# Rework of how the gate product of the first chunk in the last expert layer is shared among engines, with the tensor engine's waits and issue order in `experts1`

A Trainium2 kernel in raw Bass, reviewed for correctness before it was run.

## The reference

~~~python
import numpy as np
import jax
import jax.numpy as jnp
def _softmax(x, axis=-1):
    return jax.nn.softmax(x, axis=axis)
def _gelu(x):
    return jax.nn.gelu(x, approximate=True)
def _silu(x):
    return jax.nn.silu(x)
def _sigmoid(x):
    return jax.nn.sigmoid(x)
def _layernorm(x, axis=-1, eps=1e-05):
    m = jnp.mean(x, axis=axis, keepdims=True)
    v = jnp.var(x, axis=axis, keepdims=True)
    return (x - m) / jnp.sqrt(v + eps)
def _scatter_add(tgt, idx, src, axis=0):
    return tgt.at[idx].add(src)
def _segment_sum(src, seg, n):
    return jax.ops.segment_sum(src, seg, n)
kernel_name = 'mk_xattn_ffn_d2_seqx_r8_725ac4'
def setup_inputs(seed: int=0):
    np.random.seed(seed)
    _w = jnp.asarray
    def _rec_inputs():
        import jax
        import jax.numpy as jnp
        _rk = jax.random.key(seed)
        x = 7.22e-05 + 1 * jax.random.normal(jax.random.fold_in(_rk, 1), (4, 512, 128), jnp.float32)
        _lenS = 512 - jax.random.randint(jax.random.fold_in(_rk, 7), (4,), 0, max(1, 512 // 4) + 1, jnp.int32)
        _lenS2 = 32 - jax.random.randint(jax.random.fold_in(_rk, 8), (4,), 0, max(1, 32 // 4) + 1, jnp.int32)
        _ctx_1024P = jax.random.normal(jax.random.fold_in(_rk, 11), (4, 16, 128), jnp.float32)
        _ctx_1024c = jax.random.dirichlet(jax.random.fold_in(_rk, 511), 0.3 * jnp.ones((16,), jnp.float32), (4, 32))
        _ctx_1024t = jnp.einsum('bsk,bkd->bsd', _ctx_1024c, _ctx_1024P)
        _ctx_1024t = _ctx_1024t * jax.lax.rsqrt(jnp.mean(jnp.square(_ctx_1024t)) + 1e-12) * 0.953939
        ctx_1024 = 4.13588e-05 + 0.999923 * (_ctx_1024t + 0.3 * jax.random.normal(jax.random.fold_in(_rk, 611), (4, 32, 128), jnp.float32))
        _validS = jnp.arange(512)[None, :] < _lenS[:, None]
        _validS2 = jnp.arange(32)[None, :] < _lenS2[:, None]
        _causal = jnp.tril(jnp.ones((512, 512), dtype=bool))
        mask_BxS2_bf0 = jnp.logical_not(jnp.ones((4, 32), dtype=bool))
        return (x, ctx_1024, mask_BxS2_bf0)
    x, ctx_1024, mask_BxS2_bf0 = _rec_inputs()
    def _L0_xattn_setup():
        import jax, jax.numpy as jnp
        import numpy as np
        C = 128
        B, SQ, SKV = (4, 256, 256)
        key = jax.random.key(seed)
        ks = jax.random.split(key, 10)
        s = 1.0 / np.sqrt(C)
        return {'x': jax.random.normal(ks[0], (B, SQ, C), jnp.float32), 'content_embeddings': jax.random.normal(ks[1], (B, SKV, C), jnp.float32), 'Wq': jax.random.normal(ks[2], (C, C), jnp.float32) * s, 'bq': jnp.zeros((C,), jnp.float32), 'Wk': jax.random.normal(ks[3], (C, C), jnp.float32) * s, 'bk': jnp.zeros((C,), jnp.float32), 'Wv': jax.random.normal(ks[4], (C, C), jnp.float32) * s, 'bv': jnp.zeros((C,), jnp.float32), 'Wo': jax.random.normal(ks[5], (C, C), jnp.float32) * s, 'bo': jnp.zeros((C,), jnp.float32)}
    _L0_xattn_all = _L0_xattn_setup()
    _L0_xattn_in = {k: v for k, v in _L0_xattn_all.items() if k in ('Wq', 'bq', 'Wk', 'bk', 'Wv', 'bv', 'Wo', 'bo')}
    del _L0_xattn_all
    def _L0_ffn_setup():
        import jax, jax.numpy as jnp
        import numpy as np
        B, T, E, C, H, G = (2, 256, 8, 128, 256, 16)
        key = jax.random.key(seed)
        ks = jax.random.split(key, 7)
        return {'hidden_states': jax.random.normal(ks[0], (B, T, C), jnp.float32), 'w_red': jax.random.normal(ks[1], (C, G), jnp.float32) * 0.02, 'wg': jax.random.normal(ks[2], (E, G), jnp.float32), 'W1': jax.random.normal(ks[3], (E, C, H), jnp.float32) * 0.02, 'b1': jax.random.normal(ks[4], (E, H), jnp.float32) * 0.02, 'W2': jax.random.normal(ks[5], (E, H, C), jnp.float32) * 0.02, 'b2': jax.random.normal(ks[6], (E, C), jnp.float32) * 0.02}
    _L0_ffn_all = _L0_ffn_setup()
    _L0_ffn_in = {k: v for k, v in _L0_ffn_all.items() if k in ('w_red', 'wg', 'W1', 'b1', 'W2', 'b2')}
    del _L0_ffn_all
    def _L1_xattn_setup():
        import jax, jax.numpy as jnp
        import numpy as np
        DIM = 128
        N_HEAD = 16
        BS, QLEN, KLEN = (4, 256, 256)
        key = jax.random.key(seed)
        ks = jax.random.split(key, 12)
        s = 1.0 / np.sqrt(DIM)
        inp = {'q_in': jax.random.normal(ks[0], (BS, QLEN, DIM), jnp.float32), 'k_in': jax.random.normal(ks[1], (BS, KLEN, DIM), jnp.float32), 'v_in': jax.random.normal(ks[2], (BS, KLEN, DIM), jnp.float32), 'key_padding_mask': jnp.zeros((BS, KLEN), dtype=bool), 'Wq': jax.random.normal(ks[3], (DIM, DIM), jnp.float32) * s, 'bq': jnp.zeros((DIM,), jnp.float32), 'Wk': jax.random.normal(ks[4], (DIM, DIM), jnp.float32) * s, 'bk': jnp.zeros((DIM,), jnp.float32), 'Wv': jax.random.normal(ks[5], (DIM, DIM), jnp.float32) * s, 'bv': jnp.zeros((DIM,), jnp.float32), 'Wo': jax.random.normal(ks[6], (DIM, DIM), jnp.float32) * s, 'bo': jnp.zeros((DIM,), jnp.float32)}
        return inp
    _L1_xattn_all = _L1_xattn_setup()
    _L1_xattn_in = {k: v for k, v in _L1_xattn_all.items() if k in ('Wq', 'bq', 'Wk', 'bk', 'Wv', 'bv', 'Wo', 'bo')}
    del _L1_xattn_all
    def _L1_ffn_setup():
        import jax, jax.numpy as jnp
        import numpy as np
        B, S, H = (1, 256, 128)
        E = 16
        I = 96
        TOPK = 4
        G = 4
        TOPK_G = 2
        SCALE = 2.5
        N_SHARED = 1
        def _route(x, gate_w, gate_bias):
            n = x.shape[0]
            logits = jnp.einsum('nh,eh->ne', x.astype(jnp.float32), gate_w)
            scores = jax.nn.sigmoid(logits)
            sb = scores + gate_bias
            gs = sb.reshape(n, G, E // G)
            group_scores = jnp.sum(jax.lax.top_k(gs, 2)[0], axis=-1)
            _, gidx = jax.lax.top_k(group_scores, TOPK_G)
            gmask = jnp.sum(jax.nn.one_hot(gidx, G, dtype=sb.dtype), axis=1)
            emask = jnp.repeat(gmask, E // G, axis=-1)
            masked = jnp.where(emask > 0, sb, -jnp.inf)
            _, tidx = jax.lax.top_k(masked, TOPK)
            w = jnp.take_along_axis(scores, tidx, axis=1)
            w = w / (jnp.sum(w, axis=-1, keepdims=True) + 1e-20)
            return (tidx, w * SCALE)
        key = jax.random.key(seed)
        ks = jax.random.split(key, 9)
        def rn(k, shape, scale=0.02):
            return jax.random.normal(k, shape, dtype=jnp.float32) * scale
        return dict(hidden_states=jax.random.normal(ks[0], (B, S, H), dtype=jnp.float32), gate_w=rn(ks[1], (E, H)), gate_bias=jax.random.normal(ks[2], (E,), dtype=jnp.float32) * 0.1, w1=rn(ks[3], (E, I, H)), w2=rn(ks[4], (E, H, I)), w3=rn(ks[5], (E, I, H)), ws1=rn(ks[6], (I * N_SHARED, H)), ws2=rn(ks[7], (H, I * N_SHARED)), ws3=rn(ks[8], (I * N_SHARED, H)))
    _L1_ffn_all = _L1_ffn_setup()
    _L1_ffn_in = {k: v for k, v in _L1_ffn_all.items() if k in ('gate_w', 'gate_bias', 'w1', 'w2', 'w3', 'ws1', 'ws2', 'ws3')}
    del _L1_ffn_all
    return {'x': x, 'ctx_1024': ctx_1024, 'mask_BxS2_bf0': mask_BxS2_bf0, 'L0_xattn_Wq': _L0_xattn_in['Wq'], 'L0_xattn_bq': _L0_xattn_in['bq'], 'L0_xattn_Wk': _L0_xattn_in['Wk'], 'L0_xattn_bk': _L0_xattn_in['bk'], 'L0_xattn_Wv': _L0_xattn_in['Wv'], 'L0_xattn_bv': _L0_xattn_in['bv'], 'L0_xattn_Wo': _L0_xattn_in['Wo'], 'L0_xattn_bo': _L0_xattn_in['bo'], 'L0_ffn_w_red': _L0_ffn_in['w_red'], 'L0_ffn_wg': _L0_ffn_in['wg'], 'L0_ffn_W1': _L0_ffn_in['W1'], 'L0_ffn_b1': _L0_ffn_in['b1'], 'L0_ffn_W2': _L0_ffn_in['W2'], 'L0_ffn_b2': _L0_ffn_in['b2'], 'L1_xattn_Wq': _L1_xattn_in['Wq'], 'L1_xattn_bq': _L1_xattn_in['bq'], 'L1_xattn_Wk': _L1_xattn_in['Wk'], 'L1_xattn_bk': _L1_xattn_in['bk'], 'L1_xattn_Wv': _L1_xattn_in['Wv'], 'L1_xattn_bv': _L1_xattn_in['bv'], 'L1_xattn_Wo': _L1_xattn_in['Wo'], 'L1_xattn_bo': _L1_xattn_in['bo'], 'L1_ffn_gate_w': _L1_ffn_in['gate_w'], 'L1_ffn_gate_bias': _L1_ffn_in['gate_bias'], 'L1_ffn_w1': _L1_ffn_in['w1'], 'L1_ffn_w2': _L1_ffn_in['w2'], 'L1_ffn_w3': _L1_ffn_in['w3'], 'L1_ffn_ws1': _L1_ffn_in['ws1'], 'L1_ffn_ws2': _L1_ffn_in['ws2'], 'L1_ffn_ws3': _L1_ffn_in['ws3']}
def reference(x, ctx_1024, mask_BxS2_bf0, L0_xattn_Wq, L0_xattn_bq, L0_xattn_Wk, L0_xattn_bk, L0_xattn_Wv, L0_xattn_bv, L0_xattn_Wo, L0_xattn_bo, L0_ffn_w_red, L0_ffn_wg, L0_ffn_W1, L0_ffn_b1, L0_ffn_W2, L0_ffn_b2, L1_xattn_Wq, L1_xattn_bq, L1_xattn_Wk, L1_xattn_bk, L1_xattn_Wv, L1_xattn_bv, L1_xattn_Wo, L1_xattn_bo, L1_ffn_gate_w, L1_ffn_gate_bias, L1_ffn_w1, L1_ffn_w2, L1_ffn_w3, L1_ffn_ws1, L1_ffn_ws2, L1_ffn_ws3):
    import jax
    import jax.numpy as jnp
    def _L0_xattn_ref(x, content_embeddings, Wq, bq, Wk, bk, Wv, bv, Wo, bo):
        import jax, jax.numpy as jnp
        import numpy as np
        C = 128
        B, SQ, SKV = (4, 256, 256)
        queries = x @ Wq.T + bq
        keys = content_embeddings @ Wk.T + bk
        values = content_embeddings @ Wv.T + bv
        scale = 1.0 / jnp.sqrt(jnp.asarray(C, x.dtype))
        scores = jnp.einsum('bqc,bkc->bqk', queries, keys) * scale
        attn = jax.nn.softmax(scores, axis=-1)
        attended = jnp.einsum('bqk,bkc->bqc', attn, values)
        out = x + attended
        return out @ Wo.T + bo
    def _L0_ffn_ref(hidden_states, w_red, wg, W1, b1, W2, b2):
        import jax, jax.numpy as jnp
        import numpy as np
        B, T, E, C, H, G = (2, 256, 8, 128, 256, 16)
        b, t, c = hidden_states.shape
        x = hidden_states.reshape(-1, c)
        x_red = x @ w_red
        wg_n = wg / jnp.maximum(jnp.linalg.norm(wg, axis=1, keepdims=True), 0.0001)
        logits = x_red @ wg_n.T
        gates = jax.nn.softmax(logits, axis=1)
        scores = jnp.max(gates, axis=1)
        idx = jnp.argmax(gates, axis=1)
        h = jnp.einsum('nc,ech->neh', x, W1) + b1[None]
        h = jnp.take_along_axis(h, idx[:, None, None], axis=1)[:, 0, :]
        h = jax.nn.gelu(h, approximate=False)
        o = jnp.einsum('nh,ehc->nec', h, W2) + b2[None]
        o = jnp.take_along_axis(o, idx[:, None, None], axis=1)[:, 0, :]
        o = o * scores[:, None]
        return o.reshape(b, t, c)
    def _L1_xattn_ref(q_in, k_in, v_in, key_padding_mask, Wq, bq, Wk, bk, Wv, bv, Wo, bo):
        import jax, jax.numpy as jnp
        import numpy as np
        DIM = 128
        N_HEAD = 16
        BS, QLEN, KLEN = (4, 256, 256)
        bs, q_len, _ = q_in.shape
        k_len = k_in.shape[1]
        h = N_HEAD
        d = DIM // h
        q = (q_in @ Wq + bq).reshape(bs, q_len, h, d).transpose(0, 2, 1, 3)
        k = (k_in @ Wk + bk).reshape(bs, k_len, h, d).transpose(0, 2, 1, 3)
        v = (v_in @ Wv + bv).reshape(bs, k_len, h, d).transpose(0, 2, 1, 3)
        score = jnp.einsum('bhqd,bhkd->bhqk', q, k) / jnp.sqrt(jnp.float32(d))
        mask = key_padding_mask[:, None, None, :]
        score = jnp.where(mask, jnp.float32(-1e+30), score)
        attn = jax.nn.softmax(score, axis=-1)
        out = jnp.einsum('bhqk,bhkd->bhqd', attn, v).transpose(0, 2, 1, 3).reshape(bs, q_len, DIM)
        return out @ Wo + bo
    def _L1_ffn_ref(hidden_states, gate_w, gate_bias, w1, w2, w3, ws1, ws2, ws3):
        import jax, jax.numpy as jnp
        import numpy as np
        B, S, H = (1, 256, 128)
        E = 16
        I = 96
        TOPK = 4
        G = 4
        TOPK_G = 2
        SCALE = 2.5
        N_SHARED = 1
        def _route(x, gate_w, gate_bias):
            n = x.shape[0]
            logits = jnp.einsum('nh,eh->ne', x.astype(jnp.float32), gate_w)
            scores = jax.nn.sigmoid(logits)
            sb = scores + gate_bias
            gs = sb.reshape(n, G, E // G)
            group_scores = jnp.sum(jax.lax.top_k(gs, 2)[0], axis=-1)
            _, gidx = jax.lax.top_k(group_scores, TOPK_G)
            gmask = jnp.sum(jax.nn.one_hot(gidx, G, dtype=sb.dtype), axis=1)
            emask = jnp.repeat(gmask, E // G, axis=-1)
            masked = jnp.where(emask > 0, sb, -jnp.inf)
            _, tidx = jax.lax.top_k(masked, TOPK)
            w = jnp.take_along_axis(scores, tidx, axis=1)
            w = w / (jnp.sum(w, axis=-1, keepdims=True) + 1e-20)
            return (tidx, w * SCALE)
        b, s, h = hidden_states.shape
        x = hidden_states.reshape(-1, h)
        tidx, tw = _route(x, gate_w, gate_bias)
        n = x.shape[0]
        combine = jnp.zeros((n, E), x.dtype).at[jnp.arange(n)[:, None], tidx].add(tw)
        g = jnp.einsum('nh,eih->nei', x, w1)
        u = jnp.einsum('nh,eih->nei', x, w3)
        hact = jax.nn.silu(g) * u * combine[:, :, None]
        y = jnp.einsum('nei,ehi->nh', hact, w2)
        shared = jnp.einsum('ni,hi->nh', jax.nn.silu(x @ ws1.T) * (x @ ws3.T), ws2)
        return (y + shared).reshape(b, s, h)
    x = x + _L0_xattn_ref(_layernorm(x, axis=-1), ctx_1024, L0_xattn_Wq, L0_xattn_bq, L0_xattn_Wk, L0_xattn_bk, L0_xattn_Wv, L0_xattn_bv, L0_xattn_Wo, L0_xattn_bo)
    x = x + _L0_ffn_ref(_layernorm(x, axis=-1), L0_ffn_w_red, L0_ffn_wg, L0_ffn_W1, L0_ffn_b1, L0_ffn_W2, L0_ffn_b2)
    x = x + _L1_xattn_ref(_layernorm(x, axis=-1), ctx_1024, ctx_1024, mask_BxS2_bf0, L1_xattn_Wq, L1_xattn_bq, L1_xattn_Wk, L1_xattn_bk, L1_xattn_Wv, L1_xattn_bv, L1_xattn_Wo, L1_xattn_bo)
    x = x + _L1_ffn_ref(_layernorm(x, axis=-1), L1_ffn_gate_w, L1_ffn_gate_bias, L1_ffn_w1, L1_ffn_w2, L1_ffn_w3, L1_ffn_ws1, L1_ffn_ws2, L1_ffn_ws3)
    return x
_drawn_inputs = setup_inputs
def setup_inputs(seed=0):
    import zlib
    import numpy as np
    out = dict(_drawn_inputs(seed))
    spreads = {'L0_xattn_bq': (0.0, 0.379),
     'L0_xattn_bk': (0.0, 0.8),
     'L0_xattn_bv': (0.0, 0.1),
     'L0_xattn_bo': (0.0, 0.1),
     'L1_xattn_bq': (0.0, 0.518),
     'L1_xattn_bk': (0.0, 0.8),
     'L1_xattn_bv': (0.0, 0.1),
     'L1_xattn_bo': (0.0, 0.1)}
    factors = {'L0_ffn_w_red': 8.0,
     'L0_ffn_wg': 8.0,
     'L0_ffn_W1': 8.0,
     'L0_ffn_b1': 8.0,
     'L0_ffn_W2': 8.0,
     'L0_ffn_b2': 8.0,
     'L1_ffn_gate_w': 8.0,
     'L1_ffn_gate_bias': 8.0,
     'L1_ffn_w1': 8.0,
     'L1_ffn_w2': 8.0,
     'L1_ffn_w3': 8.0,
     'L1_ffn_ws1': 8.0,
     'L1_ffn_ws2': 8.0,
     'L1_ffn_ws3': 8.0}
    for name, (base, spread) in spreads.items():
        noise = np.random.default_rng([zlib.crc32(name.encode()), seed]).standard_normal(out[name].shape)
        drawn = base * np.exp(spread * noise) if base else spread * noise
        out[name] = jnp.asarray(drawn.astype(out[name].dtype))
    for name, factor in factors.items():
        out[name] = (out[name] * factor).astype(out[name].dtype)
    return out
~~~

## The kernel before

This version passed the check below.

Parts that the change does not touch are left out, as marked.

~~~python
from contextlib import ExitStack
import concourse.bass as bass
from concourse import mybir
F32 = mybir.dt.float32
F32R = mybir.dt.float32r
BF16 = mybir.dt.bfloat16
U8 = mybir.dt.uint8
ALU = mybir.AluOpType
ACT = mybir.ActivationFunctionType
AX = mybir.AxisListType.X
P = 128
C = 128
B = 4
TPB = 4
NT = B * TPB
CH = TPB * P
KV = 32
H1 = 16
D1 = C // H1
E0 = 8
R0 = 16
G0 = 16
E1 = 16
I1 = 96
R1 = E1 * I1 // P
NG = 4
TOPG = 2
TOPK = 4
SCALE = 2.5
EPS = 1e-5
BIG = 1e30
N1 = R1 + 1
LAG = 2
LAG1 = 3
OUT_BLOCK = 4
CTX_COLS, W_COLS = B * KV, 4 * C
(STATS, NORM, XT, SCORES, EXP0, SOFTMAX, ATTN_T, OUT, NORM2, XT2, LOGITS, EXP0G, GATES, GATES_T, BIAS2) = ITEMS = range(15)
AFTER = {XT: 0, SCORES: 1, EXP0: 2, SOFTMAX: 3, ATTN_T: 5, OUT: 6, NORM2: 7, XT2: 9, LOGITS: 10, EXP0G: 11, GATES: 12,
         GATES_T: 14, BIAS2: 15, STATS: 14, NORM: 15}
LINKS0 = 14
PACK_A = {"ident": P, "ctxT": B * KV, "attn0_w": 4 * C, "cols": 6, "order8": E0, "bo0": C}
PACK_B = {"attn1_w": 4 * C, "b1col": R0, "gate1T": E1, "gbias": E1, "blk": H1, "below": NG * NG, "bo1": C}
def xattn_moe_kernel(nc, a, out):
    with ExitStack() as ctx:
        def sb(name, shape, dt=F32):
            return ctx.enter_context(nc.sbuf_tensor(name, shape, dt))
        def sem(name):
            return ctx.enter_context(nc.semaphore(name))
        bank = [ctx.enter_context(nc.psum_tensor(f"bank{i}", [P, 512], F32)) for i in range(8)]
        x = sb("x", [P, NT, C])
        pack_a = sb("pack_a", [P, sum(PACK_A.values())])
        pack_b = sb("pack_b", [P, sum(PACK_B.values())])
        def part(buf, widths, name):
            at = 0
            for n, w in widths.items():
                if n == name:
                    return buf[:, at:at + w]
                at += w
        ident = part(pack_a, PACK_A, "ident")
        ctxT = part(pack_a, PACK_A, "ctxT")
        attn0_w = part(pack_a, PACK_A, "attn0_w").rearrange("p (w c) -> p w c", w=4)
        cols = part(pack_a, PACK_A, "cols")
        order8 = part(pack_a, PACK_A, "order8")
        bo0 = part(pack_a, PACK_A, "bo0")
        attn1_w = part(pack_b, PACK_B, "attn1_w").rearrange("p (w c) -> p w c", w=4)
# ... lines 66 to 82 left out
        sel0 = sb("sel0", [2 * E0, E0, P], F32R)
        sel1 = sb("sel1", [P, R1, P], F32R)
        xTh = sb("xTh", [C, NT * P], F32R)
        xTl = sb("xTl", [C, NT * P], F32R)
        gT = sb("gT", [P, NT * P], F32R)
        gTs = sb("gTs", [2 * E0, CH])
        kT0 = sb("kT0", [C, B * KV])
# ... lines 90 to 166 left out
        with nc.sbuf_tensor("wf", [C, 2 * (R1 * P + I1)], F32) as wf, nc.sbuf_tensor("w2_0", [P, R0, C], F32) as w2_0:
# ... lines 168 to 286 left out
        def tiles(buf, b):
            return buf[:, bass.ds(b * TPB, TPB)]
        def chunk(buf, b):
            return buf[:, bass.ds(b * CH, CH)]
        def cut(buf, r):
# ... lines 292 to 310 left out
        LATE = {0: "add", 1: "norm", 2: "transpose", 3: "logits", R1: "turn"}
        ROUTE = {4: (0,), 5: (1,), 6: (2,), 7: (3,), 8: (4,), 9: (5,), 10: (6,), 11: (7, 8)}
        REST = range(1, B)
        def gate_bank(r):
            return r % 2 if r < R1 else 6
        def up_bank(r):
            return 2 + r % 2 if r < R1 else 7
        def before(r, c, first):
            if r >= 4:
                return c * N1 + (r - 3)
# ... lines 321 to 343 left out
        def _(act_e):
            act_e.dma_start(rows16[:, :], a["rows16"]).then_inc(s.ld_rows, 16)
            act_e.dma_start(w1f, a["w1"]).then_inc(s.ld_w1, 16)
            act_e.dma_start(sel0f, a["sel0"]).then_inc(s.ld_sel, 16)
            act_e.dma_start(sel1f, a["sel1"]).then_inc(s.ld_sel, 16)
            act_e.dma_start(mask8[:, :], a["mask"].broadcast_to([P, B * KV])).then_inc(s.ld_mask, 16)
            def copy_xT(k, b, n):
                act_e.wait_ge(s.tr_ready[k], b + 1)
                nc.scalar.copy(xT[:, k % 2, :], bank[n][:, :]).then_inc(s.xT_ready[k], 1)
            def round_xT(k, b):
                act_e.wait_ge(s.xT_ready[k], b + 1)
                nc.scalar.copy(chunk(xTh, b), xT[:, k % 2, :]).then_inc(s.xTh_ready[k], 1)
            def item(n, b):
                if n == XT:
# ... lines 358 to 370 left out
                elif n == GATES_T:
                    act_e.wait_ge(s.gT0_mm, b + 1)
                    nc.scalar.copy(gTs[:, :], bank[5][0:2 * E0, :]).then_inc(s.gTs_ready, 1)
                    act_e.wait_ge(s.gTs_ready, b + 1)
                    nc.scalar.copy(chunk(gT, b)[0:2 * E0], gTs[:, :]).then_inc(s.gT0_ready, 1)
            act_e.wait_ge(s.dve_const, 1)
            nc.scalar.activation(warm[:, :], onesb[:, 0:1], ACT.Exp)
# ... lines 378 to 388 left out
            for n in range(SCORES, len(ITEMS)):
# ... lines 390 to 397 left out
                if n == XT2:
                    act_e.wait_ge(s.ld_sel, 32)
                    nc.scalar.copy(sel0[:, :, :], sel0f).then_inc(s.sel_ready, 1)
                    act_e.wait_ge(s.cleared, 2)
                    nc.scalar.copy(sel1[0:2 * E1, :, :], sel1f).then_inc(s.sel_ready, 1)
                if n == EXP0G:
                    for b in range(B):
# ... lines 405 to 450 left out
            for i in range(NT + 4):
# ... lines 452 to 462 left out
                for b in starts(i, LG4):
                    logits1(b)
                if i % 2 == 0 and 1 <= i // 2 <= 5:
                    n = i // 2 - 1
                    if n == 0:
                        act_e.wait_ge(s.o_added, B)
                        act_e.wait_ge(s.gul_ready, 8)
                        act_e.wait_ge(s.ld_w2_1, 32)
                    src, rows, own = w2_piece(n)
                    nc.scalar.copy(w2h[rows, own, :], src).then_inc(s.w2h_ready, 1)
            def turn_copy(b, n):
                act_e.wait_ge(s.gT1_mm, b + 1)
                nc.scalar.copy(chunk(gT, b)[0:2 * E1], bank[n][0:2 * E1, :]).then_inc(s.gT1_ready, 1)
            turn_copy(0, 6)
            def high(r, c, first=False):
                act_e.wait_ge(s.hm_ready1, c * N1 + (r + 1))
                if before(r, c, first) is not None:
                    act_e.wait_ge(s.hm_used1, before(r, c, first))
                m = P if r < R1 else I1
                nc.scalar.copy(hmh_slot(r)[0:m], hm_slot(r)[0:m]).then_inc(s.hmh_ready, 1)
            def copy_out(c):
                act_e.wait_ge(s.hm_used1, c * N1)
                nc.scalar.copy(outT, bank[4][:, :]).then_inc(s.outT_ready, 1)
            def experts1(c, first=False):
                for r in range(N1):
                    m = P if r < R1 else I1
                    if r == LAG1 and not first:
                        copy_out(c)
                    act_e.wait_ge(s.h_ready1, c * N1 + (r + 1))
                    if before(r, c, first) is not None:
                        act_e.wait_ge(s.hm_ready1, before(r, c, first))
                    nc.scalar.activation(act_slot(r)[0:m], bank[gate_bank(r)][0:m, :], ACT.Silu).then_inc(s.act_ready1, 1)
                    if first and r < R1:
                        act_e.wait_ge(s.e_ready1, r + 1)
                        if r >= 2:
                            act_e.wait_ge(s.hm_ready1, r - 1)
                        nc.scalar.copy(gx[:, r % 2, :], bank[5][:, :]).then_inc(s.gx_ready, 1)
                    if r >= 1:
                        high(r - 1, c, first)
                    elif not first:
                        high(N1 - 1, c - 1)
                    if first and LATE.get(r) == "transpose":
                        copy_xT(3, B - 1, 6)
                        round_xT(3, B - 1)
                    if first and LATE.get(r) == "logits":
                        logits1(B - 1)
                if first:
                    for b in REST:
                        turn_copy(b, 6 + (b + 1) % 2)
            experts1(0, first=True)
            with act_e.Fori(1, B) as c:
                experts1(c)
            high(N1 - 1, B - 1)
            copy_out(B)
        @block.gpsimd
        def _(pool):
            n_step = [0]
            def step(ins):
                n_step[0] += 1
                ins.then_inc(s.pool_step, 1)
                pool.wait_ge(s.pool_step, n_step[0])
            def rstd_of(k, b):
                pool.wait_ge(s.ln_var[k], b + 1)
                pool.wait_ge(s.pool_step, 1)
                nc.gpsimd.tensor_scalar(ve[:, k % 2, :], mv[:, k % 2, :, 1], EPS, None, ALU.add).then_inc(s.ln_eps[k], 1)
                pool.wait_ge(s.ln_eps[k], b + 1)
                nc.gpsimd.tensor_tensor(rstd[:, k % 2, :], ve[:, k % 2, :], mhalf[:, 0:TPB], ALU.pow).then_inc(s.ln_rstd[k], 1)
            def low_half(k, b):
                pool.wait_ge(s.xTh_ready[k], b + 1)
                nc.gpsimd.tensor_tensor(chunk(xTl, b), xT[:, k % 2, :], chunk(xTh, b).bitcast(F32),
                                        ALU.subtract).then_inc(s.xTl_ready[k], 1)
            def low_gu(n):
                w, q = divmod(n, 4)
                width = (R1 * P + I1) // 4
                own = slice(q * width, (q + 1) * width)
                pool.wait_ge(s.guh_ready, n + 1)
                nc.gpsimd.tensor_tensor(gu1l[:, w, own], gu1f[:, w, own], gu1h[:, w, own].bitcast(F32),
                                        ALU.subtract).then_inc(s.gul_ready, 1)
            def low_w1(q):
                pool.wait_ge(s.w1h_ready, q + 1)
                nc.gpsimd.tensor_tensor(w1l[:, q * 512:(q + 1) * 512], w1f[:, q * 512:(q + 1) * 512],
                                        w1h[:, q * 512:(q + 1) * 512].bitcast(F32), ALU.subtract).then_inc(s.w1l_ready, 1)
            def block_diagonal(src, dst, b, ready):
                nc.gpsimd.tensor_tensor(dst[:, b, :, :], rows_of(src[:, b * KV:(b + 1) * KV], H1),
                                        over(blk, KV), ALU.mult).then_inc(ready, 1)
            step(nc.gpsimd.memset(mhalf[:, :], -0.5))
            step(nc.gpsimd.memset(R0w[:, :], 0.0))
            step(nc.gpsimd.memset(R1w[:, :], 0.0))
            rstd_of(0, 0)
            nc.gpsimd.memset(gT[:, :].bitcast(F32), 0.0).then_inc(s.cleared, 1)
            nc.gpsimd.memset(sel1[:, :, :].bitcast(F32), 0.0).then_inc(s.cleared, 1)
            pool.wait_ge(s.wgss_ready, 1)
            step(nc.gpsimd.tensor_scalar(wgss[:, :], wgss[:, :], 1e-8, None, ALU.max))
            nc.gpsimd.tensor_tensor(wginv[:, :], wgss[:, :], mhalf[0:E0, 0:1], ALU.pow).then_inc(s.wginv_ready, 1)
            rstd_of(0, 1)
            pool.wait_ge(s.ld_b, 16)
            pool.wait_ge(s.kv_ready, 4)
            for b in range(B):
                block_diagonal(vT1, Vblk, b, s.vblk_ready)
# ... lines 562 to 564 left out
            for q in range(1, 4):
                low_w1(q)
            nc.gpsimd.tensor_copy(R1w[:, 0:E1], gate1T).then_inc(s.r1_ready, 1)
            nc.gpsimd.tensor_scalar(bo16[:, :], bo1, 1.0 / H1, None, ALU.mult).then_inc(s.bo16_ready, 1)
            pool.wait_ge(s.bo16_ready, 1)
            for b in range(B):
                pool.wait_ge(s.v1_copied, b + 1)
                nc.gpsimd.tensor_tensor(V1[:, b, :, :], V1[:, b, :, :],
                                        bo16[:, :].unsqueeze(1).broadcast_to([P, 4, C]), ALU.add).then_inc(s.v1_ready, 1)
                block_diagonal(kT1, Kblk, b, s.kblk_ready)
            for b in range(1, B):
# ... lines 576 to 578 left out
                low_half(1, b)
            pool.wait_ge(s.ld_mask, 16)
            for b in range(B):
                nc.gpsimd.tensor_scalar(maskrow[:, b, :, :], rows_of(mask8[:, b * KV:(b + 1) * KV], H1), -BIG / P, None,
                                        ALU.mult).then_inc(s.mask_ready, 1)
            for b in range(B - 1):
                rstd_of(2, b)
                for n in range(3 * b, min(3 * b + 3, 8)):
                    low_gu(n)
            for i in range(NT + 4):
                if 1 <= i <= NT:
                    t = i - 1
                    pool.wait_ge(s.rz1_ready, t + 1)
                    if t >= 2:
                        pool.wait_ge(s.t1_mm, t - 1)
                    nc.gpsimd.tensor_tensor(an1[:, t % 2, :, :], at1[:, t % 2, :, :], over(rz1[:, t % 2, :], KV),
                                            ALU.mult).then_inc(s.an1_ready, 1)
                if i == LN3:
                    rstd_of(2, B - 1)
                for b in starts(i, ADD):
                    rstd_of(3, b)
                for b in starts(i, T4):
                    low_half(3, b)
                if i % 2 == 0 and 1 <= i // 2 <= 5:
                    n = i // 2 - 1
                    src, rows, own = w2_piece(n)
                    pool.wait_ge(s.w2h_ready, n + 1)
                    nc.gpsimd.tensor_tensor(w2l[rows, own, :], src, w2h[rows, own, :].bitcast(F32),
                                            ALU.subtract).then_inc(s.w2l_ready, 1)
            def low(r, c, first=False):
                pool.wait_ge(s.hmh_ready, c * N1 + (r + 1))
                if before(r, c, first) is not None:
                    pool.wait_ge(s.hm_used1, before(r, c, first))
                m = P if r < R1 else I1
                nc.gpsimd.tensor_tensor(hml_slot(r)[0:m], hm_slot(r)[0:m], hmh_slot(r)[0:m].bitcast(F32),
                                        ALU.subtract).then_inc(s.hml_ready, 1)
            for r in range(R1):
                pool.wait_ge(s.prod_ready1, r + 1)
                pool.wait_ge(s.gx_ready, r + 1)
                if r >= 4:
                    pool.wait_ge(s.hml_ready, r - 3)
                nc.gpsimd.tensor_tensor(hm[:, r % 4, :], act[:, r % 4, :], gx[:, r % 2, :],
                                        ALU.mult).then_inc(s.hm_ready1, 1)
                if LATE.get(r) == "add":
                    rstd_of(3, B - 1)
                if r >= 1:
                    low(r - 1, 0, first=True)
                if LATE.get(r) == "logits":
                    low_half(3, B - 1)
            low(R1 - 1, 0, first=True)
            low(R1, 0, first=True)
            with pool.Fori(1, B) as c:
                for r in range(N1):
                    low(r, c)
        @block.vector
        def _(v):
            n_link = [0]
            def step(ins):
                n_link[0] += 1
                ins.then_inc(s.dve_link, 1)
                v.wait_ge(s.dve_link, n_link[0])
            def statistics(k, b):
                xc = tiles(x, b)
                for j in range(TPB):
                    last = nc.vector.bn_stats(st[:, k % 2, j, :], xc[:, j, :])
                last.then_inc(s.ln_stats[k], 1)
                v.wait_ge(s.ln_stats[k], b + 1)
                for j in range(TPB):
                    last = nc.vector.bn_aggr(mv[:, k % 2, j, :], st[:, k % 2, j, :])
                last.then_inc(s.ln_var[k], 1)
            def normalise(k, b):
                xc = tiles(x, b)
                v.wait_ge(s.ln_rstd[k], b + 1)
                for j in range(TPB):
                    last = nc.vector.tensor_scalar(xn[:, k % 2, j, :], xc[:, j, :], mv[:, k % 2, j, 0:1],
                                                   rstd[:, k % 2, j:j + 1], ALU.subtract, ALU.mult)
                last.then_inc(s.xn_ready[k], 1)
            def add_to_x(b, n, ready, signal):
# ... lines 657 to 664 left out
            def item(n, b):
# ... lines 666 to 677 left out
                elif n == SOFTMAX:
                    v.wait_ge(s.exp0_ready, b + 1)
                    item_step(b, nc.vector.tensor_reduce(z0[:, :], s0[:, :, :], AX, ALU.add))
                    item_step(b, nc.vector.reciprocal(z0[:, :], z0[:, :]))
                    nc.vector.tensor_tensor(attn0[:, :, :], s0[:, :, :], over(z0[:, :], KV), ALU.mult).then_inc(s.attn0_ready, 1)
                elif n == OUT:
                    add_to_x(b, 5, s.out0_mm, s.x1_ready)
# ... lines 685 to 687 left out
                elif n == LOGITS:
# ... lines 689 to 692 left out
                    item_step(b, nc.vector.tensor_tensor(oh0[:, :, :], lg0[:, :, :], over(m0[:, :], E0), ALU.is_equal))
                    item_step(b, nc.vector.tensor_tensor(oh0[:, :, :], oh0[:, :, :], rows_of(order8, TPB), ALU.mult))
                    item_step(b, nc.vector.tensor_reduce(m0[:, :], oh0[:, :, :], AX, ALU.max))
                    item_step(b, nc.vector.tensor_tensor(oh0[:, :, :], oh0[:, :, :], over(m0[:, :], E0), ALU.is_equal))
                elif n == GATES:
                    v.wait_ge(s.ex0_ready, b + 1)
                    item_step(b, nc.vector.tensor_reduce(z0[:, :], lt0[:, :, :], AX, ALU.add))
                    item_step(b, nc.vector.reciprocal(z0[:, :], z0[:, :]))
                    item_step(b, nc.vector.tensor_tensor(oh0[:, :, :], oh0[:, :, :], over(z0[:, :], E0), ALU.mult))
                    item_step(b, nc.vector.tensor_copy(gateh0[:, :, :], oh0[:, :, :]))
                    nc.vector.tensor_copy(gate0[:, :, 0, :], gateh0[:, :, :].bitcast(F32))
# ... lines 704 to 712 left out
            v.wait_ge(s.ld_a, 16)
            nc.vector.tensor_scalar(bqrep[:, :], ones[:, :], cols[:, 1:2], None, ALU.mult).then_inc(s.dve_const, 1)
            item(NORM, 0)
            v.wait_ge(s.ld_rows, 16)
# ... lines 717 to 722 left out
            v.wait_ge(s.wginv_ready, 1)
            nc.vector.tensor_scalar(wgn[:, :], wg_sb, wginv[:, 0:1], None, ALU.mult).then_inc(s.wgn_ready, 1)
            item(SOFTMAX, 0)
            v.wait_ge(s.v0_mm, 1)
# ... lines 727 to 738 left out
            def experts0(c, last_chunk=False):
                for r in range(R0):
# ... lines 741 to 744 left out
                    nc.vector.tensor_tensor(hm[:, r % 4, :], act[:, r % 4, :], bank[2 + r // 2 % 2][:, :],
                                            ALU.mult).then_inc(s.hm_ready, 1)
                    for n, b in side(r, c):
                        item(n, b)
# ... lines 749 to 783 left out
            def route(piece, t0, t1):
# ... lines 785 to 805 left out
                elif piece == 2:
# ... lines 807 to 810 left out
                    step(nc.vector.tensor_tensor(equal, others, own, ALU.is_equal))
                    step(nc.vector.tensor_tensor(equal, equal, below.unsqueeze(1).broadcast_to([P, n, NG, NG]), ALU.mult))
                    step(nc.vector.tensor_tensor(above, above, equal, ALU.add))
                    step(nc.vector.tensor_reduce(gk[:, t, :], above, AX, ALU.add))
                elif piece == 3:
                    step(nc.vector.tensor_scalar(gk[:, t, :], gk[:, t, :], float(TOPG), -BIG, ALU.is_ge, ALU.mult))
                    step(nc.vector.tensor_tensor(rc[:, t, :].rearrange("p t (g w) -> p t g w", g=NG),
                                                 sbs[:, t, :].rearrange("p t (g w) -> p t g w", g=NG),
# ... lines 819 to 822 left out
                elif piece == 4:
                    nc.vector.tensor_tensor(ra[:, t, :], rc[:, t, :], fourth, ALU.is_gt)
                    step(nc.vector.tensor_tensor(rb[:, t, :], rc[:, t, :], fourth, ALU.is_equal))
                    step(nc.vector.tensor_reduce(thr[:, t], ra[:, t, :], AX, ALU.add))
                    nc.vector.tensor_scalar(thr[:, t], thr[:, t], -1.0, float(TOPK), ALU.mult, ALU.add)
                    running(rb, rc, 1)
                elif piece == 5:
# ... lines 830 to 832 left out
                elif piece == 6:
                    step(nc.vector.tensor_tensor(rd[:, t, :], rd[:, t, :], over(thr[:, t], E1), ALU.is_le))
                    step(nc.vector.tensor_tensor(rb[:, t, :], rb[:, t, :], rd[:, t, :], ALU.mult))
                    step(nc.vector.tensor_tensor(ra[:, t, :], ra[:, t, :], rb[:, t, :], ALU.add))
                    step(nc.vector.tensor_tensor(ra[:, t, :], ra[:, t, :], sg[:, t, :], ALU.mult))
                elif piece == 7:
                    step(nc.vector.tensor_reduce(thr[:, t], ra[:, t, :], AX, ALU.add))
                    step(nc.vector.tensor_scalar(thr[:, t], thr[:, t], 1e-20, None, ALU.add))
                    step(nc.vector.reciprocal(thr[:, t], thr[:, t]))
                    step(nc.vector.tensor_scalar(thr[:, t], thr[:, t], SCALE, None, ALU.mult))
                elif piece == 8:
                    step(nc.vector.tensor_tensor(ra[:, t, :], ra[:, t, :], over(thr[:, t], E1), ALU.mult))
                    step(nc.vector.tensor_copy(gateh1[:, t, :], ra[:, t, :]))
                    nc.vector.tensor_copy(gate1[:, t, 0, :], gateh1[:, t, :].bitcast(F32))
# ... lines 847 to 851 left out
                if 1 <= i <= NT:
                    total(i - 1)
                if i < NT:
                    shift(i)
                if 1 <= i <= NT:
                    inverse(i - 1)
                if i == LN3:
                    statistics(2, B - 1)
                if i == NORM3:
                    normalise(2, B - 1)
                for b in starts(i, ADD):
                    add_attention(b)
                    statistics(3, b)
                for b in starts(i, NORM4):
                    normalise(3, b)
                if i > LG4:
                    if i == LG4 + 1:
                        v.wait_ge(s.sg_ready, 1)
                    route(i - LG4 - 1, 0, TPB)
            route(8, 0, TPB)
            def add_out(c):
                v.wait_ge(s.out_mm, c)
                nc.vector.tensor_tensor(tiles(x, c - 1), tiles(x, c - 1), quarters(6), ALU.add).then_inc(s.o_added1, 1)
            def experts1(c, first=False):
                for r in range(N1):
                    m = P if r < R1 else I1
                    v.wait_ge(s.act_ready1, c * N1 + (r + 1))
                    if r < R1:
                        nc.vector.tensor_tensor(act_slot(r), act_slot(r), bank[up_bank(r)][:, :],
                                                ALU.mult).then_inc(s.prod_ready1, 1)
                        if not first:
                            v.wait_ge(s.prod_ready1, c * R1 + (r + 1))
                            v.wait_ge(s.e_ready1, c * R1 + (r + 1))
                            v.wait_ge(s.hml_ready, before(r, c, first))
                            nc.vector.tensor_tensor(hm_slot(r), act_slot(r), bank[5][:, :],
                                                    ALU.mult).then_inc(s.hm_ready1, 1)
                    else:
                        if first:
                            v.wait_ge(s.hm_ready1, R1)
                        else:
                            v.wait_ge(s.hml_ready, c * N1)
                        nc.vector.tensor_tensor(hm_slot(r)[0:m], act_slot(r)[0:m], bank[up_bank(r)][0:m, :],
                                                ALU.mult).then_inc(s.hm_ready1, 1)
                    if r == OUT_BLOCK and not first:
                        add_out(c)
                    late = LATE.get(r) if first else None
                    if late == "add":
                        statistics(3, B - 1)
                    elif late == "norm":
                        normalise(3, B - 1)
                    for piece in ROUTE.get(r, ()) if first else ():
                        if piece == 0:
                            v.wait_ge(s.sg_ready, B)
                        route(piece, TPB, NT)
            add_attention(B - 1)
            experts1(0, first=True)
            with v.Fori(1, B) as c:
                experts1(c)
            add_out(B)
        @block.tensor
        def _(pe):
            def mm(dst, lhsT, rhs, start=True, stop=True):
                return nc.tensor.matmul(dst, lhsT, rhs, start=start, stop=stop, skip_group_check=True)
            def split_mm(dst, wh, wl, xh, xl):
                mm(dst, wh, xh, start=True, stop=False)
                mm(dst, wh, xl, start=False, stop=False)
                return mm(dst, wl, xh, start=False, stop=True)
            def transposes(k, b, n):
                pe.wait_ge(s.xn_ready[k], b + 1)
# ... lines 921 to 923 left out
            def item(n, b):
# ... lines 925 to 928 left out
                elif n == SCORES:
# ... lines 930 to 932 left out
                    for j in range(TPB):
                        last = mm(quarters(6)[:, j, :], cut(xT[:, 0, :], j), A0[:, :])
                    last.then_inc(s.s0_mm, 1)
                elif n == ATTN_T:
# ... lines 937 to 940 left out
                elif n == OUT:
                    pe.wait_ge(s.aT0_ready, b + 1)
                    for j in range(TPB):
                        mm(quarters(5)[:, j, :], cut(xT[:, 0, :], j), attn0_w[:, 3, :], stop=False)
                        last = mm(quarters(5)[:, j, :], cut(aT0, j), V0[:, bass.ds(b, 1), :].rearrange("p o c -> p (o c)"),
                                  start=False)
                    last.then_inc(s.out0_mm, 1)
                elif n == XT2:
                    transposes(1, b, 6)
                elif n == LOGITS:
                    pe.wait_ge(s.xT_ready[1], b + 1)
                    for j in range(TPB):
                        last = mm(quarters(7)[:, j, :], cut(xT[:, 1, :], j), R0w[:, :])
                    last.then_inc(s.lg0_mm, 1)
                elif n == GATES_T:
# ... lines 956 to 960 left out
                elif n == BIAS2:
                    pe.wait_ge(s.gTs_ready, b + 1)
                    for j in range(TPB):
                        last = mm(quarters(6)[:, j, :], cut(gTs, j), b2_sb)
                    last.then_inc(s.b2_mm, 1)
            def values1(b):
# ... lines 967 to 970 left out
            pe.wait_ge(s.ld_a, 16)
            mm(bank[0][:, 0:P], attn0_w[:, 0, :], ctxT).then_inc(s.kv_mm, 1)
            item(XT, 0)
            pe.wait_ge(s.kv_ready, 1)
            mm(bank[4][:, 0:P], attn0_w[:, 1, :], kT0[:, :]).then_inc(s.a0_mm, 1)
            pe.wait_ge(s.dve_const, 2)
            mm(bank[6][:, 0:P], bqrep[:, :], kT0[:, :]).then_inc(s.a0_mm, 1)
            mm(bank[1][:, 0:P], attn0_w[:, 2, :], ctxT).then_inc(s.kv_mm, 1)
            pe.wait_ge(s.a0_ready, 2)
            item(SCORES, 0)
            pe.wait_ge(s.ld_b, 16)
            mm(bank[2][:, 0:P], attn1_w[:, 0, :], ctxT).then_inc(s.kv_mm, 1)
            mm(bank[3][:, 0:P], attn1_w[:, 2, :], ctxT).then_inc(s.kv_mm, 1)
            pe.wait_ge(s.kv_ready, 2)
            for b in range(B):
# ... lines 986 to 992 left out
            pe.wait_ge(s.wgT_ready, 1)
            mm(bank[4][:, P:P + E0], w_redT, wgnT[:, :]).then_inc(s.r0_mm, 1)
            pe.wait_ge(s.kv_ready, 4)
            for b in range(B - 1):
# ... lines 997 to 1036 left out
            def queries(b):
                pe.wait_ge(s.xT_ready[2], b + 1)
                if b:
                    pe.wait_ge(s.qT_ready, b)
                mm(bank[7][:, :], attn1_w[:, 1, :], xT[:, 0, :]).then_inc(s.q_mm, 1)
            def scores(i):
                b = i // TPB
# ... lines 1044 to 1059 left out
            def attn_values(i):
                b, j = i // TPB, i % TPB
                pe.wait_ge(s.aT1_ready, i + 1)
                if i == 0:
                    pe.wait_ge(s.o_added, B)
                if j == 0 and b >= 2:
                    pe.wait_ge(s.x3_ready, b - 1)
                for g in range(4):
                    last = mm(quarters(4 + b % 2)[:, j, :], aT1[:, i % 2, g, :], V1[:, b, g, :],
                              start=(g == 0), stop=(g == 3))
                last.then_inc(s.av_mm, 1)
            def logits1(b):
                pe.wait_ge(s.xT_ready[3], b + 1)
                for j in range(TPB):
                    last = mm(quarters(7)[:, j, :], cut(xT[:, 1, :], j), R1w[:, :])
                last.then_inc(s.lg1_mm, 1)
            def turn_gates(b, n):
# ... lines 1077 to 1099 left out
                    transposes(3, b, 6)
                for b in starts(i, LG4):
                    pe.wait_ge(s.qT_ready, B)
                    logits1(b)
            pe.wait_ge(s.gate1_ready, 1)
            turn_gates(0, 6)
            pe.wait_ge(s.x3_ready, B)
            pe.wait_ge(s.gul_ready, 8)
            pe.wait_ge(s.w2l_ready, 5)
            def second(r, c):
                m = P if r < R1 else I1
                pe.wait_ge(s.hmh_ready, c * N1 + (r + 1))
                mm(bank[4][:, :], w2h[0:m, r, :], hmh_slot(r)[0:m], start=(r == 0), stop=False)
                mm(bank[4][:, :], w2l[0:m, r, :], hmh_slot(r)[0:m], start=False, stop=False)
                pe.wait_ge(s.hml_ready, c * N1 + (r + 1))
                mm(bank[4][:, :], w2h[0:m, r, :], hml_slot(r)[0:m], start=False, stop=(r == R1)).then_inc(s.hm_used1, 1)
            def turn_out(c):
                pe.wait_ge(s.outT_ready, c)
                for j in range(TPB):
                    last = nc.tensor.transpose(quarters(6)[:, j, :], cut(outT, j), ident)
                last.then_inc(s.out_mm, 1)
            def experts1(c, first=False):
                base = c * N1
                pe.wait_ge(s.xTl_ready[3], c + 1)
                for r in range(N1):
                    m = P if r < R1 else I1
                    rows = slice(r * P, r * P + m)
                    if r == R1:
                        if not first:
                            pe.wait_ge(s.o_added1, c)
                    elif r >= 2:
                        pe.wait_ge(s.hm_ready1, base + (r - 1))
                    elif not first:
                        pe.wait_ge(s.hm_ready1, base + (r - 2))
                    for bk, w in ((gate_bank(r), 0), (up_bank(r), 1)):
                        last = split_mm(bank[bk][0:m, :], gu1h[:, w, rows], gu1l[:, w, rows], chunk(xTh, c), chunk(xTl, c))
                    last.then_inc(s.h_ready1, 1)
                    if r < R1:
                        if r == 0:
                            pe.wait_ge(s.gT1_ready, c + 1)
                        if r >= 1:
                            pe.wait_ge(s.gx_ready if first else s.hm_ready1, r if first else base + r)
                        elif not first:
                            pe.wait_ge(s.hm_ready1, base - 1)
                        mm(bank[5][:, :], sel1[:, r, :], chunk(gT, c)).then_inc(s.e_ready1, 1)
                    if r >= LAG1:
                        if r == LAG1 and not first:
                            pe.wait_ge(s.outT_ready, c)
                        second(r - LAG1, c)
                    elif not first:
                        second(N1 + r - LAG1, c - 1)
                    if r == OUT_BLOCK and not first:
                        turn_out(c)
                    late = LATE.get(r) if first else None
                    if late == "transpose":
                        transposes(3, B - 1, 6)
                    elif late == "logits":
                        logits1(B - 1)
                    elif late == "turn":
                        pe.wait_ge(s.gate1_ready, 2)
                        pe.wait_ge(s.hm_ready1, N1)
                        for b in REST:
                            if b == B - 1:
                                pe.wait_ge(s.gT1_ready, B - 2)
                            turn_gates(b, 6 + (b + 1) % 2)
            experts1(0, first=True)
            with pe.Fori(1, B) as c:
                experts1(c)
            for r in range(N1 - LAG1, N1):
                second(r, B - 1)
            turn_out(B)
def kernel(x, ctx_1024, mask_BxS2_bf0, L0_xattn_Wq, L0_xattn_bq, L0_xattn_Wk, L0_xattn_bk, L0_xattn_Wv, L0_xattn_bv,
           L0_xattn_Wo, L0_xattn_bo, L0_ffn_w_red, L0_ffn_wg, L0_ffn_W1, L0_ffn_b1, L0_ffn_W2, L0_ffn_b2,
           L1_xattn_Wq, L1_xattn_bq, L1_xattn_Wk, L1_xattn_bk, L1_xattn_Wv, L1_xattn_bv, L1_xattn_Wo, L1_xattn_bo,
           L1_ffn_gate_w, L1_ffn_gate_bias, L1_ffn_w1, L1_ffn_w2, L1_ffn_w3, L1_ffn_ws1, L1_ffn_ws2, L1_ffn_ws3):
    import numpy as np
    import concourse.bacc as bacc
    from concourse.bass_utils import run_bass_kernel_spmd
    def up(*parts):
        return np.stack([np.asarray(q) for q in parts], axis=1)
    def rows(v, n=P):
        return np.broadcast_to(np.asarray(v).reshape(1, -1), (n, np.asarray(v).size))
# ... lines 1182 to 1200 left out
    arrays = {
# ... lines 1202 to 1204 left out
        "rows16": np.concatenate([np.asarray(L0_ffn_w_red).T, wg16, np.tile(np.asarray(L0_ffn_b2), (2, 1))], axis=1),
        "mask": np.asarray(mask_BxS2_bf0).reshape(1, B * KV),
        "sel0": np.broadcast_to(np.tile(np.eye(E0, dtype=np.float32), (2, 1))[:, :, None], (2 * E0, E0, P)),
        "sel1": np.tile(np.repeat(np.eye(E1, dtype=np.float32), I1, axis=1), (2, 1)).reshape(2 * E1, R1, P),
# ... lines 1209 to 1217 left out
    aps = {k[3:]: nc.dram_tensor(k, v.shape, mybir.dt.from_np(v.dtype), kind="ExternalInput").ap()
           for k, v in arrays.items()}
    out = nc.dram_tensor("out_x", (B, CH, C), F32, kind="ExternalOutput").ap()
# ... lines 1221 to 1224 left out
~~~

## The change

In the first chunk of the last expert layer, GpSimd multiplied every activation block by its gate, after ScalarE had copied the gate from PSUM to SBUF. The change gives the first `ON_POOL` = 3 blocks to VectorE, which reads the gate straight from bank 5, so GpSimd starts the chunk with less work. TensorE now releases the gate and up banks on `prod_ready1`, which comes earlier than `hm_ready1`. It also issues the lagged second matmuls before the gate broadcast, so that the broadcast's wait does not hold them back.

~~~diff
--- before.py
+++ after.py
@@ -31,8 +31,9 @@
 BIG = 1e30
 N1 = R1 + 1
 LAG = 2
 LAG1 = 3
+ON_POOL = 3
 OUT_BLOCK = 4
 CTX_COLS, W_COLS = B * KV, 4 * C
 (STATS, NORM, XT, SCORES, EXP0, SOFTMAX, ATTN_T, OUT, NORM2, XT2, LOGITS, EXP0G, GATES, GATES_T, BIAS2) = ITEMS = range(15)
 AFTER = {XT: 0, SCORES: 1, EXP0: 2, SOFTMAX: 3, ATTN_T: 5, OUT: 6, NORM2: 7, XT2: 9, LOGITS: 10, EXP0G: 11, GATES: 12,
@@ -491,11 +492,11 @@
                     act_e.wait_ge(s.h_ready1, c * N1 + (r + 1))
                     if before(r, c, first) is not None:
                         act_e.wait_ge(s.hm_ready1, before(r, c, first))
                     nc.scalar.activation(act_slot(r)[0:m], bank[gate_bank(r)][0:m, :], ACT.Silu).then_inc(s.act_ready1, 1)
-                    if first and r < R1:
+                    if first and ON_POOL <= r < R1:
                         act_e.wait_ge(s.e_ready1, r + 1)
-                        if r >= 2:
+                        if r >= ON_POOL + 2:
                             act_e.wait_ge(s.hm_ready1, r - 1)
                         nc.scalar.copy(gx[:, r % 2, :], bank[5][:, :]).then_inc(s.gx_ready, 1)
                     if r >= 1:
                         high(r - 1, c, first)
@@ -612,14 +613,16 @@
                 m = P if r < R1 else I1
                 nc.gpsimd.tensor_tensor(hml_slot(r)[0:m], hm_slot(r)[0:m], hmh_slot(r)[0:m].bitcast(F32),
                                         ALU.subtract).then_inc(s.hml_ready, 1)
             for r in range(R1):
-                pool.wait_ge(s.prod_ready1, r + 1)
-                pool.wait_ge(s.gx_ready, r + 1)
-                if r >= 4:
-                    pool.wait_ge(s.hml_ready, r - 3)
-                nc.gpsimd.tensor_tensor(hm[:, r % 4, :], act[:, r % 4, :], gx[:, r % 2, :],
-                                        ALU.mult).then_inc(s.hm_ready1, 1)
+                if r >= ON_POOL:
+                    pool.wait_ge(s.hm_ready1, r)
+                    pool.wait_ge(s.prod_ready1, r + 1)
+                    pool.wait_ge(s.gx_ready, r - ON_POOL + 1)
+                    if r >= 4:
+                        pool.wait_ge(s.hml_ready, r - 3)
+                    nc.gpsimd.tensor_tensor(hm[:, r % 4, :], act[:, r % 4, :], gx[:, r % 2, :],
+                                            ALU.mult).then_inc(s.hm_ready1, 1)
                 if LATE.get(r) == "add":
                     rstd_of(3, B - 1)
                 if r >= 1:
                     low(r - 1, 0, first=True)
@@ -878,12 +881,13 @@
                     v.wait_ge(s.act_ready1, c * N1 + (r + 1))
                     if r < R1:
                         nc.vector.tensor_tensor(act_slot(r), act_slot(r), bank[up_bank(r)][:, :],
                                                 ALU.mult).then_inc(s.prod_ready1, 1)
-                        if not first:
+                        if not first or r < ON_POOL:
                             v.wait_ge(s.prod_ready1, c * R1 + (r + 1))
                             v.wait_ge(s.e_ready1, c * R1 + (r + 1))
-                            v.wait_ge(s.hml_ready, before(r, c, first))
+                            if not first:
+                                v.wait_ge(s.hml_ready, before(r, c, first))
                             nc.vector.tensor_tensor(hm_slot(r), act_slot(r), bank[5][:, :],
                                                     ALU.mult).then_inc(s.hm_ready1, 1)
                     else:
                         if first:
@@ -1126,29 +1130,29 @@
                     rows = slice(r * P, r * P + m)
                     if r == R1:
                         if not first:
                             pe.wait_ge(s.o_added1, c)
-                    elif r >= 2:
-                        pe.wait_ge(s.hm_ready1, base + (r - 1))
-                    elif not first:
-                        pe.wait_ge(s.hm_ready1, base + (r - 2))
+                    elif r >= 2 or not first:
+                        pe.wait_ge(s.prod_ready1, c * R1 + (r - 1))
                     for bk, w in ((gate_bank(r), 0), (up_bank(r), 1)):
                         last = split_mm(bank[bk][0:m, :], gu1h[:, w, rows], gu1l[:, w, rows], chunk(xTh, c), chunk(xTl, c))
                     last.then_inc(s.h_ready1, 1)
-                    if r < R1:
-                        if r == 0:
-                            pe.wait_ge(s.gT1_ready, c + 1)
-                        if r >= 1:
-                            pe.wait_ge(s.gx_ready if first else s.hm_ready1, r if first else base + r)
-                        elif not first:
-                            pe.wait_ge(s.hm_ready1, base - 1)
-                        mm(bank[5][:, :], sel1[:, r, :], chunk(gT, c)).then_inc(s.e_ready1, 1)
                     if r >= LAG1:
                         if r == LAG1 and not first:
                             pe.wait_ge(s.outT_ready, c)
                         second(r - LAG1, c)
                     elif not first:
                         second(N1 + r - LAG1, c - 1)
+                    if r < R1:
+                        if r == 0:
+                            pe.wait_ge(s.gT1_ready, c + 1)
+                        if first and r > ON_POOL:
+                            pe.wait_ge(s.gx_ready, r - ON_POOL)
+                        elif r >= 1:
+                            pe.wait_ge(s.hm_ready1, base + r)
+                        elif not first:
+                            pe.wait_ge(s.hm_ready1, base - 1)
+                        mm(bank[5][:, :], sel1[:, r, :], chunk(gT, c)).then_inc(s.e_ready1, 1)
                     if r == OUT_BLOCK and not first:
                         turn_out(c)
                     late = LATE.get(r) if first else None
                     if late == "transpose":
~~~

## The check

The check is the build for the chip, then a run in the instruction-level simulator with its race detector on. The run must end, and the outputs must be finite and agree with the reference within bounds. The ways it can end:

A. it passes
B. a data race: two accesses to the same memory (SBUF, PSUM or DRAM) that nothing orders, a PSUM bank conflict among them
C. a semaphore race: a wait that different increments can meet, or an increment or clear that is not ordered with a wait and can change what the wait sees
D. deadlock or hang: instructions wait on each other for ever, whether the build finds the cycle, the simulator stops, or the run times out
E. NaN or inf turns up in an output or on the way
F. wrong values: finite, but they differ from the reference by more than the check allows
G. a read of memory that was never written or still holds another tile's data, or an access out of bounds
H. the build refuses the kernel: no space, an operand or instruction that the hardware rules do not allow, or a check of the builder such as low-precision accumulation
I. the chip stops the program with an error

## The review, before the run

Constants: R1 = 12, N1 = 13, LAG1 = 3, ON_POOL = 3. Chunk 0 is unrolled; chunks 1 to 3 run in `Fori`.

**`hm_ready1`, which two engines increment (least trusted place).** In chunk 0 VectorE makes increments 1 to 3, GpSimd 4 to 12, and VectorE 13.
- GpSimd's first increment follows `pool.wait_ge(s.hm_ready1, r)` with r = 3, so it cannot overtake VectorE's three.
- VectorE's block 12 keeps `v.wait_ge(s.hm_ready1, R1)`.
- The increments are totally ordered, and the total per chunk is still 13.

**`gx_ready`.** It now counts 9, for blocks 3 to 11.
- GpSimd waits for `r - ON_POOL + 1`: block 3 needs 1 and block 11 needs 9.
- TensorE at r > 3 waits for `r - ON_POOL`, which is block r-1's copy.
- The two `gx` slots are first written at r = 3 (slot 1) and r = 4 (slot 0). Reuse at r = 5 waits `hm_ready1` ≥ 4, which is block 3's product, the previous reader of slot 1.
- GpSimd reads no unwritten slot.

**Bank 5.** TensorE writes it; VectorE reads blocks 0 to 2 and ScalarE reads 3 to 11.
- VectorE waits `e_ready1` ≥ r+1.
- TensorE at r = 1, 2, 3 waits `hm_ready1` ≥ r, so block r-1 has been read. At r = 4 it waits `gx_ready` ≥ 1, ScalarE's read of block 3.
- ScalarE's first read follows e_ready1 ≥ 4, and that matmul followed hm_ready1 ≥ 3, so the two readers are ordered.
- The earlier attention use of bank 5 ends before `x3_ready` ≥ B.
- Chunk 1, r = 0 waits hm_ready1 ≥ 12, which covers GpSimd's last product and therefore the last copy.

The Trainium skill's PSUM page says two engines on one bank and quadrant collide even when both only read. The handovers above exclude that.

**Banks 0 to 3.** The new wait is `prod_ready1` ≥ 12c + r - 1, the product of two blocks back.
- That product waited for its Silu, so both the gate bank and the up bank have been read.
- Across chunks, r = 0 waits 12c - 1 (block 10 of the previous chunk) and r = 1 waits 12c (block 11). Both match the bank parity.

**Banks 6 and 7.** Block 12 in chunk 0 has no direct wait, but gx_ready ≥ 2 at r = 5 puts ScalarE past its bank 7 logits read. Later chunks keep `o_added1` and the `hm_ready1` waits.

**`act` and `hm` slots.**
- Silu at r ≥ 4 waits hm_ready1 ≥ r - 3, which covers both VectorE's and GpSimd's reads.
- Blocks 0 to 3 are the first use of each `hm` slot in this layer. GpSimd at r = 4 still waits hml_ready ≥ 1, which implies ScalarE's rounding read is over too.
- VectorE waits `prod_ready1` before it re-reads its in-place product.
- Old layer-0 readers of `hm` on TensorE precede `e_ready1`.

**Progress with the second matmuls moved up.**
- At r, `second(r-3)` needs `low(r-3)` from GpSimd's trip r-2 (in later chunks trip r-3) and `high(r-3)` from ScalarE's trip r-2. Neither needs the gate broadcast of r.
- In chunk 0, r = 3 needs hml_ready ≥ 1. GpSimd's trip 1 provides it after `rstd_of(3, B-1)`, whose statistics follow VectorE's block 0.
- At r = 5, hml_ready ≥ 3 needs GpSimd's block 3, whose gate was broadcast at r = 3.
- In later chunks, r = 2 runs `second(12, c-1)` before broadcast 2. Its halves come after Silu 0, so they are available. At r = 3 `copy_out(c)` needs only that and `high(1)`, and broadcast 1 has already been issued.
- `turn_out` at r = 4 follows broadcast 4, so VectorE reaches `add_out`.

**Legality and numerics.** The new product has one PSUM and one SBUF input, the form the later chunks already use. The fp32 values are the same as through `gx`. The new loop expression `c * R1 + (r - 1)` resembles those already used on VectorE.

What remains is the unseen part of `before` and possible buffer aliasing; neither is changed.

Chances: A 90%, B 3%, C 2%, D 3%, E 0.3%, F 0.7%, G 0.4%, H 0.5%, I 0.1%.

Forecast: A.

## The result

The version passed the check.

## Which parts matter

Each of these was run through the same check:

- the change without its part at lines 616 to 621 (from `pool.wait_ge(s.prod_ready1, r + 1)`) of the kernel before: deadlocked ("DeadlockException: Deadlock detected! / simulate(): machine quiescent with 53 timeline(s) still parked — deadlock: /   core 0 I-2032: parked on SemWait { wait: SyncWait { sync_type: semaphore, id: 216, ant_name: Some("ln_rstd3"), wait_mode: sem_ge_imm, wait_value: Some(4), wait_reg: None }, receive_overhead_ns: 7 }")
- the change without its part at lines 1130 to 1133 (from `elif r >= 2:`) of the kernel before: passed the check
- the change without its part at lines 1137 to 1151 (from `if r < R1:`) of the kernel before: deadlocked ("DeadlockException: Deadlock detected! / simulate(): machine quiescent with 56 timeline(s) still parked — deadlock: /   core 0 I-2030: parked on SemWait { wait: SyncWait { sync_type: semaphore, id: 186, ant_name: Some("e_ready1"), wait_mode: sem_ge_imm, wait_value: Some(2), wait_reg: None }, receive_overhead_ns: 7 }")

## Why

Three things had to hold: the hand-over of bank 5, the counts on the shared semaphores, and progress with the second matmuls moved up. The constants are R1 = 12, N1 = 13, LAG1 = 3 and ON_POOL = 3.

**Counts of `gx_ready`.** In chunk 0 ScalarE now copies only blocks 3 to 11, so the semaphore reaches 9 instead of 12. Each waiter had to be re-based. GpSimd waits `pool.wait_ge(s.gx_ready, r - ON_POOL + 1)`, 1 to 9. TensorE waits `pe.wait_ge(s.gx_ready, r - ON_POOL)` only for r > 3. Two runs show what happens when one side is left behind.

- **TensorE's part left out.** TensorE at r = 1 waits `gx_ready` ≥ 1 before gate broadcast 1. ScalarE's first copy stands in its trip 3 and needs `e_ready1` ≥ 4. Only broadcast 0 has been issued, so VectorE parks at r = 1 on `e_ready1` ≥ 2, the wait the tool printed.
- **GpSimd's part left out.** GpSimd parks in trip 0 on `gx_ready` ≥ 1, ahead of `rstd_of(3, B - 1)` in the same trip. VectorE finishes its r = 1 products and parks in `normalise(3, B - 1)` on `ln_rstd[3]` ≥ 4, the printed wait. TensorE's transposes at r = 2 need that normalised tile. ScalarE's `copy_xT` at r = 2 needs the transposes, and it stands before the ScalarE copy that GpSimd wants.

**Bank 5.** TensorE writes it; VectorE reads blocks 0 to 2 and ScalarE reads 3 to 11, all in chunk 0. Broadcasts 1 to 3 wait `hm_ready1` ≥ r, which is VectorE's product of the block before. From r = 4 the wait is ScalarE's copy of the block before. The boundary is exact. With `r >= ON_POOL` in place of `r > ON_POOL`, broadcast 3 would wait for `gx_ready` ≥ 0 and could overwrite block 2 while VectorE reads it (not run). The Trainium skill's PSUM page says that two engines on one bank and quadrant collide, so this order matters beyond the data.

**`hm_ready1`.** VectorE makes increments 1 to 3, GpSimd 4 to 12, VectorE 13. `pool.wait_ge(s.hm_ready1, r)` orders the first hand-over directly. The chain through broadcast 3, `e_ready1` ≥ 4 and the first `gx` copy gives the same order. Whether the direct wait is needed for the race detector was not run. `v.wait_ge(s.hm_ready1, R1)` orders the second hand-over.

**Gate and up banks.** `pe.wait_ge(s.prod_ready1, c * R1 + (r - 1))` waits for the product two blocks back. That product follows its Silu, so both banks have been read. The run that kept the old `hm_ready1` wait here also passed, so the looser wait is not required to pass the check.

**Progress.** `second(r - LAG1, c)` now precedes broadcast r. In chunk 0 at r = 3 it needs `low(0)`, which GpSimd issues in trip 1, where it now has no product and waits for no `gx`. At r = 5 it needs `low(2)`, which follows block 3's product, and that block's broadcast is already out. In later chunks `second(12, c-1)` at r = 2 needs the halves of the previous chunk's block 12, which ScalarE rounds after Silu 0 of the new chunk; they do not need broadcast 2.

The third run removed the new waits and the new order together, so it does not say whether the reordering alone matters. What any part gains in time is also not shown.

## On a chip

The pass does not show that the chip gives the same values, or that the new division of work is faster there. The bank 5 hand-over rests on increments attached to the producing instructions, which the PSUM page says fire on completion; nothing shown is a chip run of it.

## The review in hindsight

The forecast was right. Two steps decided it. One was the re-basing of `gx_ready` ("It now counts 9, for blocks 3 to 11"), checked against both waiters. The other was the progress trace: "In chunk 0, r = 3 needs hml_ready ≥ 1. GpSimd's trip 1 provides it after `rstd_of(3, B-1)`". The two deadlocking runs break just these places: the TensorE wait on an early `gx_ready`, and the GpSimd trips that must reach `rstd_of` and `low` without one.

Calling `hm_ready1` the least trusted place was reasonable, and the new GpSimd wait does order its first hand-over, as the review said. Broadcast 3 and the first `gx` copy give that order too. The old wait on the gate and up banks also passes; that run does not test the review's finding that the new one is safe, which rests on its own argument and on the run of the full change.

## What to carry to other kernels

When some trips of a producer are moved to another engine, list every wait on each semaphore whose increments change (here `gx_ready`, which lost three, while `hm_ready1` kept its total) and check its number: two runs here deadlocked because one side kept its old waits on `gx_ready`. Check the first trip after the boundary on its own, with real numbers, for both the count and the last reader of the shared PSUM bank. Then follow each engine's program order past each wait, new or kept, since work unrelated to the moved product (here a layer norm step) can stand behind it. Replacing a wait may prove optional, as it did on the gate and up banks, where the old wait also passed; no run left the wait out altogether.
